# A change to a kernel

A Trainium2 kernel in raw Bass. Each change is traced through the code before it is run; then its result is given, and at the end why.

## The inputs

From the reference program:

~~~python
kernel_name = 'mk_perceiver_d2_seqx_r8_67aae6'
~~~

The reference program's inputs, by name, type and shape:

~~~text
x: float32 [1, 64, 128]
ctx_1024: float32 [1, 6272, 128]
mask_SxS2_ik0: int32 [64, 6272]
L0_xattn_W_q: float32 [128, 1024]
L0_xattn_W_k: float32 [128, 1024]
L0_xattn_W_v: float32 [128, 1024]
L0_xattn_W_o: float32 [1024, 128]
L0_attn_qkv: float32 [384, 128]
L0_attn_wo: float32 [128, 128]
L0_ffn_router_w: float32 [8, 128]
L0_ffn_gate_w: float32 [8, 512, 128]
L0_ffn_up_w: float32 [8, 512, 128]
L0_ffn_down_w: float32 [8, 128, 512]
L1_xattn_Wq: float32 [128, 1024]
L1_xattn_Wk: float32 [128, 1024]
L1_xattn_Wv: float32 [128, 1024]
L1_xattn_Wo: float32 [1024, 128]
L1_xattn_bo: float32 [128]
L1_attn_Wq: float32 [128, 128]
L1_attn_Wk: float32 [128, 128]
L1_attn_Wv: float32 [128, 128]
L1_attn_Wb: float32 [128, 4]
L1_attn_conv_w_q: float32 [128, 4]
L1_attn_conv_w_k: float32 [128, 4]
L1_attn_conv_w_v: float32 [128, 4]
L1_attn_fir_short_w: float32 [4, 32, 5]
L1_attn_fir_long_w: float32 [4, 32, 64]
L1_attn_mlp_w1: float32 [144, 128]
L1_attn_mlp_b1: float32 [128]
L1_attn_mlp_w2: float32 [128, 4]
L1_attn_mlp_b2: float32 [4]
L1_attn_logit_temp: float32 [1]
L1_attn_conv_res_logit: float32 [4]
L1_attn_rms_w: float32 [32]
L1_attn_Wo: float32 [128, 128]
L1_ffn_W_in: float32 [128, 512]
L1_ffn_b_in: float32 [512]
L1_ffn_W_out: float32 [512, 128]
L1_ffn_b_out: float32 [128]
~~~

## The kernel

This version passes the check below. Parts that the changes do not touch are left out, as marked.

~~~python
from contextlib import ExitStack
import numpy as np
import concourse.bass as bass
from concourse import mybir
P = 128
S = 64
D = 128
H = 16
DK = 64
PAIRS = H // 2
NK = 6272
KT = NK // P
CH = 7
TC = KT // CH
CK = TC * P
HALF = CK // 2
RT = H * S // P
EXPERTS = 8
FF = 512
FT = FF // P
AH, AD = 16, 8
DH, DD = 4, 32
FIR_S, FIR_L, TAPS = 5, 64, 4
ACT_TAPS = 16
QK_BANKS = ((0, 1), (2, 7))
DOWN_AT = [(6 + e // 4, e % 4 * D) for e in range(EXPERTS - 1)] + [(0, D)]
WARM = [0, 6, 6, 14, 6, 6]
FLOOR = 0.08
MASKED = -1e20
MASK_SLOTS = 5
NEVER = -1e30
LN_EPS = 1e-5
HALF_SCALE = 2.0 ** 15
CTX_SCALE = 2.0 ** 14
LEAD = 4
TURN_BANKS = ((4, 6), (5, 5))
PV_BANK = 7
ROUND = 12582912.0
ALU = mybir.AluOpType
ACT = mybir.ActivationFunctionType
AX = mybir.AxisListType.X
F32 = mybir.dt.float32
BF16 = mybir.dt.bfloat16
F16 = mybir.dt.float16
# ... lines 45 to 47 left out
CONST = {}
# ... lines 49 to 54 left out
CONST_W = _at
PARAM = {}
# ... lines 57 to 62 left out
PARAM_W = _at
def constants():
    t = np.zeros((P, CONST_W), np.float32)
    def put(name, value):
        a, b = CONST[name]
        t[:, a:b] = value
# ... lines 69 to 85 left out
def build(nc, dram):
    with ExitStack() as ctx:
        def sb(name, shape, dt=F32):
            return ctx.enter_context(nc.sbuf_tensor(name, shape, dt))
        sems = {}
        def sem(name):
            if name not in sems:
                sems[name] = ctx.enter_context(nc.semaphore(name))
            return sems[name]
        ps = ctx.enter_context(nc.psum_tensor("ps", [P, 8, 512], F32))
# ... lines 96 to 99 left out
        ctxT_parts = sb("ctxT_parts", [P, 2 * NK], F16)
        maskb = sb("maskb", [P, NK], BF16)
        ctxN_parts = ctxN[:].bitcast(F16)
        scale_diag = sb("scale_diag", [P, D])
        scale_rows = sb("scale_rows", [P, D])
        zero = sb("zero", [P, 1], BF16)
# ... lines 106 to 109 left out
        descale = sb("descale", [P, 2])
# ... lines 111 to 124 left out
        def ctxN_raw(c):
            at = NK + MASK_SLOTS * CK if c == 0 else (c - 1) * CK
            return moe[:, at:at + CK]
# ... lines 128 to 131 left out
        def C(name, rows=slice(0, P)):
            return cst[rows, CONST[name][0]:CONST[name][1]]
        def W(name, rows=slice(0, P)):
            return par[rows, PARAM[name][0]:PARAM[name][1]]
        ident = C("ident")
        regions = [[moe, EXPERTS * FF, 3 * EXPERTS * FF]]
        def late(rows, *shape):
            n = int(np.prod(shape))
            region = next(g for g in regions if g[2] - g[1] >= n)
            v = region[0][0:rows, region[1]:region[1] + n]
            region[1] += n
            return v.rearrange("p (a b) -> p a b", a=shape[0]) if len(shape) > 1 else v
        stats6 = sb("stats6", [P, 6])
        mv = sb("mv", [P, 2])
        veps = sb("veps", [P, 1])
        rstd = sb("rstd", [P, 1])
        xn = sb("xn", [P, D])
        xnT = sb("xnT", [P, P])
        GT_parts = sb("GT_parts", [P, 2, RT * P], F16)
        probs = sb("probs", [P, 4, CK])
        scrap = probs[:, 2:4, :].rearrange("p b k -> p (b k)")
        probsT = sb("probsT", [P, 2, CK])
        probsT_parts = probsT[:].rearrange("p b k -> p (b k)").bitcast(F16).rearrange("p (b h k) -> p b h k", b=2, h=2)
        negmax = sb("negmax", [P, (CH + 1) * RT])
        alpha = sb("alpha", [P, CH * RT])
        chunksum = sb("chunksum", [P, CH * RT])
        den = sb("den", [P, RT])
        rden = sb("rden", [P, RT])
        U = sb("U", [P, RT, D])
        GT = U
        UT = sb("UT", [P, RT, P])
        OT = sb("OT", [P, PAIRS, 2, S])
        QT = OT[:, 0:4, :, :].rearrange("p j a s -> p (j a) s")
        qk = probsT[:, 1, 0:2 * D]
        vblk = sb("vblk", [P, PAIRS, 2, AD])
        aqT = probsT[:, 1, 2 * D:3 * D]
        kexp = UT[:].rearrange("p r (a t) -> p (r a) t", a=2)
        sm = probs[:, 0, 0:8 * S].rearrange("p (h t) -> p h t", h=8)
# ... lines 170 to 172 left out
        PT = probsT[:, 0, 0:4 * P].rearrange("p (j c) -> p j c", j=4)
        rot1 = PT[:, 0:2, :].rearrange("p a b -> p (a b)")
        rot2 = PT[:, 2:4, :].rearrange("p a b -> p (a b)")
        o_s = sb("o_s", [S, D])
        oT = sb("oT", [P, 2, S])
        nlog = sb("nlog", [P, 1])
        eprob = sb("eprob", [P, EXPERTS])
        top8 = sb("top8", [P, 8])
        topi = sb("topi", [P, 8], U32)
        topf = sb("topf", [P, 8])
        chosen = sb("chosen", [P, 2, EXPERTS])
        rt16 = sb("rt16", [P, 2 * EXPERTS])
        pairsum = sb("pairsum", [P, 2])
        meanw = sb("meanw", [P, EXPERTS])
        coef = sb("coef", [P, EXPERTS])
        share = sb("share", [P, 3, EXPERTS])
        sg = probs[:, 0:2, 0:FT * S]
        hT = probsT[:, :, 0:FT * P].rearrange("p b (f a s) -> p b f a s", f=FT, a=2)
        o1 = late(P, D)
        o1T = late(P, P)
        qkv_pad = [sb(f"pad{i}", [P, TAPS - 1 + S]) for i in range(3)]
        cv = late(P, 3, S)
        vpad = sb("vpad", [P, FIR_L - 1 + S])
        qkc = late(P, 2, S)
        sq = late(P, 2 * S)
        nrm = late(P, 2 * S)
        rn = late(P, 2, S)
        qkh = late(P, 2, S)
        eb = late(P, S)
        beta = late(P, S)
        kbneg = late(P, S)
        R = late(P, S)
        Z = ctxN[:, 0:S * S].rearrange("p (g c) -> p g c", g=8)
# ... lines 206 to 240 left out
        A_MADE = {"rotated": 1, "kexp": 2, "probs": 3, "ocopied": 4, "oT": 5}
        A_GIVEN = {"qkv": 1, "turned": 2, "scores": 3, "pturned": 4, "out": 5, "oturned": 6, "y": 7}
        D_GIVEN = {"qkv": 1, "beta": 2, "norm": 3, "a": 4, "b": 12, "uturned": 13, "branches": 14, "sturned": 15,
                   "hidden": 16, "gate": 17, "mturned": 18, "y": 19}
        DMAS = {"x": 1, "cst": 1, "par": 1, "in0": 2, "out0": 2, "in1": 2, "out1": 2, "small_attn": 1, "experts": 3,
                "delta": 2, "ffn": 2}
        def loaded(eng, *names):
            for name in names:
                eng.wait_ge(sem("ld_" + name), 16 * DMAS[name])
        @block.sync
        def _(sp):
            def load(name, dst, src):
                sp.dma_start(dst, dram[src]).then_inc(sem("ld_" + name), 16)
            load("x", x[:], "x")
            load("cst", cst[:], "cst")
            def load_mask(c):
                keys, slot = slice(c * CK, (c + 1) * CK), c % MASK_SLOTS
                if c >= MASK_SLOTS:
                    sp.wait_ge(sem("mask_ready"), c - MASK_SLOTS + 1)
                for a in range(2):
                    sp.dma_start(mask_raw[a * S:(a + 1) * S, slot * CK:(slot + 1) * CK],
                                 dram["mask"][:, keys]).then_inc(sem(f"ld_rest{c}" if c else "ld_mask0"), 16)
            for c in range(CH):
                keys = slice(c * CK, (c + 1) * CK)
                sp.dma_start(ctxT_raw[:, keys], dram["ctxT"][:, keys]).then_inc(sem(f"ld_ctxT{c}"), 16)
                if c == 2:
                    load_mask(0)
            for c in range(CH):
                if c:
                    load_mask(c)
                    sp.wait_ge(sem("ctxT_ready"), c)
                sp.dma_start(ctxN_raw(c), dram["ctxN"][:, c * CK:(c + 1) * CK]).then_inc(sem(f"ld_rest{c}"), 16)
                if c == 0:
                    load("par", par[:], "par")
            for name, t, src in (("out0", wv, "wv0"), ("out0", wo, "wo0"), ("ffn", win, "win"), ("ffn", wout, "wout"),
                                 ("small_attn", a_w, "a_w"), ("delta", d_w, "d_w"), ("delta", w1s, "w1s")):
                load(name, t[:], src)
            sp.wait_ge(sem("ctxT_ready"), CH)
            sp.wait_ge(sem("mask_ready"), CH)
            sp.wait_ge(sem("ctx_parts"), CH)
            load("experts", gateT, "gateT")
            load("experts", upT, "upT")
            load("experts", downT, "downT")
            sp.wait_ge(sem("g_ready"), 2)
            load("in1", w_qT, "wqT1")
            load("in1", wkT[:], "wkT1")
            sp.wait_ge(sem("y_ready"), 1)
            load("out1", wv[:], "wv1")
            load("out1", wo[:], "wo1")
            sp.wait_ge(sem("result"), 1)
            sp.dma_start(dram["out"], out_s).then_inc(sem("stored"), 16)
            sp.wait_ge(sem("stored"), 16)
        def flash_pe(pe, L):
            base = L * CH * RT
            scores_ready, shifted, exp_done = sem("scores_ready"), sem("negmax_ready"), sem("exp_done")
            copied = [sem("copied_lo"), sem("copied_hi")]
            pv_done, u_added = sem("pv_done"), sem("u_added")
            def score(c, r, i):
                n, b, first = c * RT + r, r % 2, isinstance(c, int) and c == 0
                h, (g_part, c_part) = i // 3, ((0, 0), (0, 1), (1, 0))[i % 3]
                if i == 0:
                    if not (first and r < 2):
                        pe.wait_ge(shifted, base + n - 1)
                    if first and r == RT // 2:
                        pe.wait_ge(sem("g_copied"), 2 * L + 2)
                    if r == 0 and L == 0:
                        pe.wait_ge(sem("ctxT_ready"), c + 1)
                at, width = ((0, 4 * P), (4 * P, CK - 4 * P))[h]
                ins = pe.matmul(ps[:, 2 * b + h, 0:width], GT_parts[:, g_part, r * P:(r + 1) * P],
                                ctxT_parts[:, bass.ds(2 * c * CK + (c_part * CK + at), width)],
                                start=(i % 3 == 0), stop=(i % 3 == 2))
                if i == 5:
                    ins.then_inc(scores_ready, 1)
            def turn(c, r, k):
                n, first = c * RT + r, isinstance(c, int) and c == 0
                if k == 0:
                    pe.wait_ge(exp_done, base + n + 1)
                    if not (first and r < 2):
                        pe.wait_ge(copied[0], base + n - 1)
                if k == 4 and not (first and r == 0):
                    pe.wait_ge(copied[1], base + n)
                ins = pe.transpose(ps[:, TURN_BANKS[k // 4][r % 2], (k % 4) * P:(k % 4 + 1) * P],
                                   probs[:, r % 4, k * P:(k + 1) * P], ident)
                if k == 3:
                    ins.then_inc(sem("turned_lo"), 1)
                if k == TC - 1:
                    ins.then_inc(sem("turned_hi"), 1)
            def advance(scored, turned):
                for i in range(TC):
                    if scored and i < 6:
                        score(*scored, i)
                    if turned:
                        turn(*turned, i)
            def pv(c, r):
                n, b, first = c * RT + r, r % 2, isinstance(c, int) and c == 0
                if L == 0 and r == 0:
                    pe.wait_ge(sem("ctx_parts"), c + 1)
                if not (first and r == 0):
                    pe.wait_ge(u_added, base + n)
                parts = ctxN_parts[:, bass.ds(2 * c * CK, 2 * CK)]
                for p_part, c_part in ((0, 0), (0, 1), (1, 0)):
                    for k in range(TC):
                        if k % 4 == 0 and (p_part, c_part) == (0, 0):
                            pe.wait_ge(sem("uppers"), 2 * (base + n) + 1 + k // 4)
                        if k % 4 == 0 and p_part == 1:
                            pe.wait_ge(copied[k // 4], base + n + 1)
                        ins = pe.matmul(ps[:, PV_BANK, 0:D], probsT_parts[:, b, p_part, k * P:(k + 1) * P],
                                        parts[:, c_part * CK + k * D:c_part * CK + (k + 1) * D],
                                        start=(c_part == 0 and p_part == 0 and k == 0),
                                        stop=(p_part == 1 and k == TC - 1))
                ins.then_inc(pv_done, 1)
            def chunk(c, last=False):
                for r in range(RT):
                    ahead, turned = (c, r + LEAD), (c, r + 1)
                    if r + LEAD >= RT:
                        ahead = None if last else (c + 1, r + LEAD - RT)
                    if r == RT - 1:
                        turned = None if last else (c + 1, 0)
                    advance(ahead, turned)
                    pv(c, r)
# ... lines 361 to 369 left out
            chunk(CH - 1, last=True)
        def flash_act(act, L):
            base = L * CH * RT
            nm_ready, exp_done, pv_done = sem("negmax_ready"), sem("exp_done"), sem("pv_done")
            def exps(c, r):
                n = c * RT + r
                act.wait_ge(nm_ready, base + n + 1)
                new = negmax[:, bass.ds(n + RT, 1)]
                act.activation(alpha[:, bass.ds(n, 1)], negmax[:, bass.ds(n, 1)], ACT.Exp, bias=new, scale=-1.0)
                act.activation(probs[:, r % 4, :], probs[:, r % 4, :], ACT.Exp, bias=new, scale=-1.0,
                               accum_out=chunksum[:, bass.ds(n, 1)]).then_inc(exp_done, 1)
            def uppers(c, r):
                n, b, first = c * RT + r, r % 2, isinstance(c, int) and c == 0
                act.wait_ge(sem("turned_lo"), base + n + 1)
                if not (first and r < 2):
                    act.wait_ge(pv_done, base + n - 1)
                act.activation(probsT_parts[:, b, 0, 0:4 * P], ps[:, TURN_BANKS[0][b], :], ACT.Copy,
                               scale=HALF_SCALE).then_inc(sem("uppers"), 1)
                act.wait_ge(sem("turned_hi"), base + n + 1)
                act.activation(probsT_parts[:, b, 0, 4 * P:CK], ps[:, TURN_BANKS[1][b], 0:(TC - 4) * P], ACT.Copy,
                               scale=HALF_SCALE).then_inc(sem("uppers"), 1)
            def chunk(c, last=False):
                for r in range(RT):
                    if r + 2 < RT:
                        exps(c, r + 2)
                    elif not last:
                        exps(c + 1, r + 2 - RT)
                    if r + 1 < RT:
                        uppers(c, r + 1)
                    elif not last:
                        uppers(c + 1, 0)
            exps(0, 0)
            exps(0, 1)
            uppers(0, 0)
            chunk(0)
            with act.Fori(1, CH - 1) as c:
                chunk(c)
            chunk(CH - 1, last=True)
        def flash_dve(dve, L):
            base = L * CH * RT
            scores_ready, nm_ready = sem("scores_ready"), sem("negmax_ready")
            copied = [sem("copied_lo"), sem("copied_hi")]
            pv_done, u_added, den_added = sem("pv_done"), sem("u_added"), sem("den_added")
            def maximum(c, r):
                n, b = c * RT + r, r % 2
                dve.wait_ge(scores_ready, base + n + 1)
                if L == 0 and r == 0:
                    dve.wait_ge(sem("mask_ready"), c + 1)
                if n >= 4:
                    dve.wait_ge(sem("turned_hi"), base + n - 3)
                if n >= RT:
                    dve.wait_ge(nm_ready, base + n - RT + 1)
                if L == 0:
                    added = maskb[:, c * CK:(c + 1) * CK]
                else:
                    added = zero[:].broadcast_to([P, CK])
                scored = ps[:, 2 * b:2 * b + 2, :].rearrange("p h k -> p (h k)")[:, 0:CK]
                dve.tensor_tensor_reduce(out=probs[:, r % 4, :], in0=scored, in1=added, scale=descale[:, L:L + 1],
                                         scalar=negmax[:, n:n + 1], op0=ALU.add, op1=ALU.min,
                                         accum_out=negmax[:, n + RT:n + RT + 1]).then_inc(nm_ready, 1)
            def add(c, r):
                n = c * RT + r
                dve.wait_ge(sem("exp_done"), base + n + 1)
                if n >= RT:
                    dve.wait_ge(den_added, base + n - RT + 1)
                dve.scalar_tensor_tensor(den[:, r:r + 1], den[:, r:r + 1], alpha[:, n:n + 1],
                                         chunksum[:, n:n + 1], ALU.mult, ALU.add).then_inc(den_added, 1)
                dve.wait_ge(pv_done, base + n + 1)
                if n >= RT:
                    dve.wait_ge(u_added, base + n - RT + 1)
                dve.scalar_tensor_tensor(U[:, r, :], U[:, r, :], alpha[:, n:n + 1],
                                         ps[:, PV_BANK, 0:D], ALU.mult, ALU.add).then_inc(u_added, 1)
            def scale(r):
                dve.wait_ge(den_added, base + (CH - 1) * RT + r + 1)
                dve.reciprocal(rden[:, r:r + 1], den[:, r:r + 1]).then_inc(sem("den_inverted"), 1)
                dve.wait_ge(u_added, base + (CH - 1) * RT + r + 1)
                dve.wait_ge(sem("den_inverted"), L * RT + r + 1)
                dve.tensor_scalar(U[:, r, :], U[:, r, :], rden[:, r:r + 1], None, ALU.mult).then_inc(
                    sem("u_scaled"), 1)
            def lowers(c, r):
                n, b = c * RT + r, r % 2
                for part, (a, w) in enumerate(((0, 4 * P), (4 * P, CK - 4 * P))):
                    dve.wait_ge(sem("uppers"), 2 * (base + n) + part + 1)
                    dve.scalar_tensor_tensor(probsT_parts[:, b, 1, a:a + w], ps[:, TURN_BANKS[part][b], 0:w],
                                             HALF_SCALE, probsT_parts[:, b, 0, a:a + w], ALU.mult,
                                             ALU.subtract).then_inc(copied[part], 1)
            for r in range(3):
                maximum(0, r)
            for n in range(CH * RT):
                c, r = n // RT, n % RT
                lowers(c, r)
                if n > 0:
                    add((n - 1) // RT, (n - 1) % RT)
                if c == CH - 1 and r > 0:
                    scale(r - 1)
                if n + 3 < CH * RT:
                    maximum((n + 3) // RT, (n + 3) % RT)
            add(CH - 1, RT - 1)
            scale(RT - 1)
        def channel_max_dve(dve, chunks):
            for c in chunks:
                dve.wait_ge(sem(f"ld_ctxT{c}"), 16)
                dve.tensor_reduce(ch_amax[:, c:c + 1], ctxT_raw[:, c * CK:(c + 1) * CK], AX, ALU.max,
                                  apply_absolute_value=True).then_inc(sem("ch_max"), 1)
        def channel_scales_dve(dve, seq):
            whole = ch_amax[:, CH + 1:CH + 2]
            dve.wait_ge(sem("ch_max"), CH)
            dve.wait_ge(sem("zeroed"), 1)
            seq(dve.tensor_reduce(whole, ch_amax[:, 0:CH + 1], AX, ALU.max))
            seq(dve.tensor_scalar(whole.bitcast(I32), whole.bitcast(I32), 0x7F800000, None, ALU.bitwise_and))
            dve.tensor_scalar(ch_back[:], whole, 1.0 / (CTX_SCALE * HALF_SCALE), None,
                              ALU.mult).then_inc(sem("ch_back"), 1)
            seq(dve.reciprocal(ch_scale[:], whole))
            dve.tensor_scalar(ch_scale[:], ch_scale[:], CTX_SCALE, None, ALU.mult).then_inc(sem("ch_scale"), 1)
# ... lines 484 to 486 left out
        def ctxT_first_dve(dve, half):
            if half == 0:
                dve.wait_ge(sem("ctxT_upper"), 1)
            keys = slice(half * HALF, (half + 1) * HALF)
            dve.scalar_tensor_tensor(ctxT_parts[:, CK + half * HALF:CK + (half + 1) * HALF], ctxT_raw[:, keys],
                                     ch_scale[:], ctxT_parts[:, keys], ALU.mult,
                                     ALU.subtract).then_inc(sem("ctxT_ready" if half else "ctxT_lower"), 1)
        def bound_dve(dve, seq, L, total):
            b = bound[:, L, :]
            seq(dve.tensor_copy(b[:, 0:3], total))
            if L == 0:
                seq(dve.tensor_scalar(b[:, 3:4], b[:, 0:1], b[:, 1:2], b[:, 2:3], ALU.mult, ALU.mult))
            else:
                seq(dve.tensor_tensor(b[:, 1:2], b[:, 1:2], b[:, 2:3], ALU.add))
                seq(dve.tensor_scalar(b[:, 3:4], b[:, 0:1], b[:, 1:2], float(D), ALU.mult, ALU.mult))
            dve.tensor_scalar(b[:, 3:4], b[:, 3:4], 2.0 ** -60, 3e38, ALU.max, ALU.min).then_inc(sem("bound"), 1)
        def scale_g_dve(dve, seq, L):
            b = bound[:, L, :]
            dve.wait_ge(sem("bound_root"), L + 1)
            seq(dve.tensor_scalar(b[:, 4:5].bitcast(I32), b[:, 4:5].bitcast(I32), 0x7F800000, None, ALU.bitwise_and))
            seq(dve.tensor_scalar(g_scale[:, L:L + 1], b[:, 4:5], ch_back[:], HALF_SCALE, ALU.mult, ALU.mult))
            return b[:, 4:5]
        def descale_dve(dve, seq, L, kappa):
            seq(dve.reciprocal(descale[:, L:L + 1], kappa))
            seq(dve.tensor_scalar(descale[:, L:L + 1], descale[:, L:L + 1], -(DK ** -0.5), None, ALU.mult))
        def bound_pool(pool, L):
            pool.wait_ge(sem("bound"), L + 1)
            pool.tensor_tensor(bound[:, L, 4:5], bound[:, L, 3:4], C("power"), ALU.pow).then_inc(sem("bound_root"), 1)
        def norm_dve(dve, seq, i):
            seq(dve.bn_stats(stats6[:], x[:]))
            seq(dve.bn_aggr(mv[:], stats6[:]))
            dve.tensor_scalar(veps[:], mv[:, 1:2], LN_EPS, None, ALU.add).then_inc(sem("ln_var"), 1)
            dve.wait_ge(sem("ln_rstd"), i + 1)
            dve.tensor_scalar(xn[:], x[:], mv[:, 0:1], rstd[:], ALU.subtract, ALU.mult).then_inc(sem("ln_xn"), 1)
            dve.wait_ge(sem("ln_turned"), i + 1)
            dve.tensor_copy(xnT[:], ps[:, 7, 0:P]).then_inc(sem("ln_xnT"), 1)
            dve.wait_ge(sem("ln_xnT"), i + 1)
        def norm_pool(pool, i):
            pool.wait_ge(sem("ln_var"), i + 1)
            pool.tensor_tensor(rstd[:], veps[:], C("power"), ALU.pow).then_inc(sem("ln_rstd"), 1)
        def stay_warm(pe, bank, k):
            for _ in range(k):
                pe.matmul(ps[:, bank, 0:P], ident, ident, start=True, stop=True)
        def norm_pe(pe, i):
            if i:
                stay_warm(pe, 2, WARM[i])
            pe.wait_ge(sem("ln_xn"), i + 1)
            pe.transpose(ps[:, 7, 0:P], xn[:], ident).then_inc(sem("ln_turned"), 1)
            stay_warm(pe, 2, 2)
        def fold_q_pe(pe, i, src):
            if i == 0:
                for j in range(PAIRS):
                    ins = pe.matmul(ps[:, j // 4, j % 4 * S:(j % 4 + 1) * S], wq[:, j * P:(j + 1) * P], src[:, 0:S],
                                    start=True, stop=True)
                ins.then_inc(sem("q_ready"), 1)
                stay_warm(pe, 6, 5)
                pe.wait_ge(sem("q_copied"), 2)
            for par_ in range(2):
                rows = slice(par_ * DK, (par_ + 1) * DK)
                if i == 0 and par_ == 1:
                    pe.wait_ge(sem("squares"), 2)
                    pe.matmul(ps[:, 7, 2 * D:2 * D + 3], C("ones"), squares[:, 0:3], start=True,
                              stop=True).then_inc(sem("bound_summed"), 1)
                for j in range(PAIRS):
                    out = ps[:, 4 + par_, j * S:(j + 1) * S]
                    if i == 0:
                        ins = pe.matmul(out, wkT[rows, j, :], QT[rows, j, :], start=True, stop=True)
                    else:
                        ins = pe.matmul(out, w_qk[par_][:, j, :], src[:, 0:S], start=True, stop=True)
                ins.then_inc(sem("g_ready"), 1)
        def fold_weights_pe(pe):
            for par_ in range(2):
                rows = slice(par_ * DK, (par_ + 1) * DK)
                for j in range(PAIRS):
                    ins = pe.matmul(ps[:, QK_BANKS[par_][j // 4], j % 4 * D:(j % 4 + 1) * D], w_qT[rows, j, :],
                                    wkT[rows, j, :], start=True, stop=True)
            ins.then_inc(sem("w_folded"), 1)
        def fold_weights_act(act):
            act.wait_ge(sem("w_folded"), 1)
            for par_ in range(2):
                for half in range(2):
                    ins = act.copy(w_qk[par_][:, 4 * half:4 * half + 4, :].rearrange("p j d -> p (j d)"),
                                   ps[:, QK_BANKS[par_][half], :])
            ins.then_inc(sem("w_qk_ready"), 1)
# ... lines 571 to 587 left out
                    sem("g_copied"), 1)
# ... lines 589 to 599 left out
                                         GT_parts[:, 0, cols], ALU.mult, ALU.subtract).then_inc(sem("g_copied"), 1)
# ... lines 601 to 604 left out
        def fold_q_act(act, i):
            if i == 0:
                loaded(act, "in0")
                act.activation(scrap[:, 0:PAIRS * D], wkT[:].rearrange("p j d -> p (j d)"), ACT.Square,
                               accum_out=squares[:, 0:1])
                act.wait_ge(sem("q_ready"), 1)
                act.copy(QT[:, 4:8, :].rearrange("p j s -> p (j s)"), ps[:, 1, 0:4 * S]).then_inc(
                    sem("q_copied"), 1)
                act.wait_ge(sem("q_copied"), 2)
                act.activation(scrap[:, PAIRS * D:PAIRS * D + PAIRS * S], QT.rearrange("p j s -> p (j s)"), ACT.Square,
                               accum_out=squares[:, 1:2]).then_inc(sem("squares"), 1)
                act.wait_ge(sem("ch_scale"), 1)
                act.activation(ctxT_parts[:, 0:CK], ctxT_raw[:, 0:CK], ACT.Copy,
                               scale=ch_scale[:]).then_inc(sem("ctxT_upper"), 1)
            act.wait_ge(sem("g_ready"), 2 * i + 2)
            if i == 2:
                act.copy(GT[:, 4:8, :].rearrange("p r c -> p (r c)"), ps[:, 5, :]).then_inc(sem("g_upper"), 1)
                return
            act.wait_ge(sem("g_scaled"), i + 1)
            act.activation(GT_parts[:, 0, 4 * P:8 * P], ps[:, 5, :], ACT.Copy,
                           scale=g_scale[:, i:i + 1]).then_inc(sem("g_upper"), 1)
        def project_pe(pe, L, i):
            stay_warm(pe, 6, 4)
            pe.wait_ge(sem("ut_copied"), 2 * i + 2)
            for j in range(PAIRS):
                for par_ in range(2):
                    h, g = 2 * j + par_, par_ * PAIRS + j
                    ins = pe.matmul(ps[par_ * DK:(par_ + 1) * DK, 2 - j // 4, j % 4 * S:(j % 4 + 1) * S],
                                    wv[:, h * DK:(h + 1) * DK], UT[:, g // 2, (g % 2) * S:(g % 2 + 1) * S],
                                    start=True, stop=True)
                if j % (PAIRS // 2) == PAIRS // 2 - 1:
                    ins.then_inc(sem("o_ready"), 1)
            stay_warm(pe, 6, 1)
            for j in range(PAIRS):
                if j == 0:
                    pe.wait_ge(sem("o_copied"), i + 1)
                if j == PAIRS // 2:
                    pe.wait_ge(sem("o_copied_act"), i + 1)
                ins = pe.matmul(ps[:, 3, 0:D], OT[:, j, :, :].rearrange("p a s -> p (a s)"), wo[:, j, :],
                                start=(j == 0), stop=(j == PAIRS - 1))
            ins.then_inc(sem("y_ready"), 1)
        def output_half(half):
            js = slice(half * PAIRS // 2, (half + 1) * PAIRS // 2)
            return OT[:, js, :, :], (ps[:, 2 - half, 0:4 * S].rearrange("p (j s) -> p j s", j=4).unsqueeze(2)
                                     .broadcast_to([P, PAIRS // 2, 2, S]))
        def project_dve(dve, i):
            dve.wait_ge(sem("o_ready"), 2 * i + 1)
            dve.tensor_copy(*output_half(0)).then_inc(sem("o_copied"), 1)
            dve.wait_ge(sem("y_ready"), i + 1)
        def project_act(act, i):
            act.wait_ge(sem("o_ready"), 2 * i + 2)
            act.copy(*output_half(1)).then_inc(sem("o_copied_act"), 1)
        def turn_u_pe(pe, L):
            for r in range(RT):
                pe.wait_ge(sem("u_scaled"), L * RT + r + 1)
                ins = pe.transpose(ps[:, r // 4, (r % 4) * P:(r % 4 + 1) * P], U[:, r, :], ident)
                if r % 4 == 3:
                    ins.then_inc(sem("u_turned"), 1)
        def turn_u_dve(dve, seq, L):
            dve.wait_ge(sem("u_turned"), 2 * L + 1)
            ut, src = UT[:, 0:4, :].rearrange("p r c -> p (r c)"), ps[:, 0, :]
            dve.wait_ge(sem("ch_back"), 1)
            dve.tensor_scalar(ut, src, ch_back[:], None, ALU.mult).then_inc(sem("ut_copied"), 1)
        def turn_u_act(act, L):
            act.wait_ge(sem("u_turned"), 2 * L + 2)
            ut, src = UT[:, 4:8, :].rearrange("p r c -> p (r c)"), ps[:, 1, :]
            act.wait_ge(sem("ch_back"), 1)
            act.activation(ut, src, ACT.Copy, scale=ch_back[:]).then_inc(sem("ut_copied"), 1)
        def windows(padded, taps):
            v = padded[:]
            return bass.AP(tensor=v.tensor, offset=v.offset, ap=[list(v.ap[0]), [1, S], [1, taps]])
        def key_products(eng, g):
            w = S - 8 * g
            return eng.tensor_tensor(Z[:, g, 0:8 * w].rearrange("p (t u) -> p t u", t=8),
                                     qkh[:, 1, 8 * g:8 * g + 8].unsqueeze(2).broadcast_to([P, 8, w]),
                                     kbneg[:, 8 * g:].unsqueeze(1).broadcast_to([P, 8, w]), ALU.mult)
        @block.tensor
        def _(pe):
# ... lines 683 to 692 left out
            stay_warm(pe, 6, 4)
            pe.wait_ge(sem("g_copied"), 1)
            flash_pe(pe, 0)
            turn_u_pe(pe, 0)
# ... lines 697 to 715 left out
            stay_warm(pe, 6, 8)
            pe.wait_ge(sem("a_made"), A_MADE["probs"])
            for j in range(4):
                ins = pe.transpose(ps[:, 4, j * P:(j + 1) * P], sm[:, 2 * j:2 * j + 2, :].rearrange("p a t -> p (a t)"),
# ... lines 720 to 739 left out
            def gate_up(e):
                b = e % 2
                if e >= 2:
                    pe.wait_ge(sem("m_h"), e - 1)
                for w, bank in ((gateT, 2 + b), (upT, 4 + b)):
                    for f in range(FT):
                        ins = pe.matmul(ps[:, bank, f * S:(f + 1) * S], w[:, (e * FT + f) * P:(e * FT + f + 1) * P],
                                        xnT[:, 0:S], start=True, stop=True)
                    ins.then_inc(sem("m_gate" if bank < 4 else "m_up"), 1)
            def down(e):
                pe.wait_ge(sem("m_h"), e + 1)
                for f in range(FT):
                    ins = pe.matmul(ps[:, DOWN_AT[e][0], DOWN_AT[e][1]:DOWN_AT[e][1] + D],
                                    hT[:, e % 2, f, :, :].rearrange("p a s -> p (a s)"), downT[:, e * FT + f, :],
                                    start=(f == 0), stop=(f == FT - 1))
                ins.then_inc(sem("m_down"), 1)
            gate_up(0)
            gate_up(1)
            pe.wait_ge(sem("squares"), 3)
            pe.matmul(ps[:, 1, 2 * D:2 * D + 3], C("ones"), squares[:, 2:5], start=True, stop=True)
            pe.wait_ge(sem("m_chosen"), 1)
            pe.matmul(ps[:, 1, 0:2 * EXPERTS], C("ones", slice(0, S)), rt16[0:S, :], start=True,
                      stop=True).then_inc(sem("m_counts"), 1)
            for e in range(2, EXPERTS):
                down(e - 2)
                gate_up(e)
            down(EXPERTS - 2)
            down(EXPERTS - 1)
            norm_pe(pe, 3)
            pe.wait_ge(sem("ln_xnT"), 4)
            fold_q_pe(pe, 1, xnT)
            pe.wait_ge(sem("g_copied"), 3)
            flash_pe(pe, 1)
            turn_u_pe(pe, 1)
            loaded(pe, "out1")
            project_pe(pe, 1, 1)
            stay_warm(pe, 6, 3)
            pe.wait_ge(sem("o1_ready"), 1)
            pe.transpose(ps[:, 7, 0:P], o1, ident).then_inc(sem("o1_turned"), 1)
            stay_warm(pe, 6, 2)
            pe.wait_ge(sem("o1T_ready"), 1)
            fold_q_pe(pe, 2, o1T)
            stay_warm(pe, 6, 1)
            pe.wait_ge(sem("g_copied"), 5)
            for r in range(RT):
                if r == RT // 2:
                    pe.wait_ge(sem("g_upper"), 3)
                ins = pe.matmul(ps[:, 3, r * S:(r + 1) * S], GT[:, r, :], o1T[:, 0:S], start=True, stop=True)
# ... lines 788 to 885 left out
        def _(pool):
            steps = [0]
            def pseq(ins):
                steps[0] += 1
                ins.then_inc(sem("pool_step"), 1)
                pool.wait_ge(sem("pool_step"), steps[0])
# ... lines 892 to 901 left out
            def mask(c):
                keys, slot = slice(c * CK, (c + 1) * CK), c % MASK_SLOTS
                pool.tensor_scalar(maskb[:, keys], mask_raw[:, slot * CK:(slot + 1) * CK], 0.0, MASKED,
                                   ALU.is_equal, ALU.mult).then_inc(sem("mask_ready"), 1)
            def ctxN_split(c):
                raw = ctxN_raw(c).rearrange("p (k d) -> p k d", d=D)
                pseq(pool.tensor_tensor(raw, raw, scale_rows[:].unsqueeze(1).broadcast_to([P, TC, D]), ALU.mult))
                upper, lower = (ctxN_parts[:, (2 * c + i) * CK:(2 * c + i + 1) * CK] for i in range(2))
                pseq(pool.tensor_copy(upper, ctxN_raw(c)))
                pool.tensor_tensor(lower, ctxN_raw(c), upper, ALU.subtract).then_inc(sem("ctx_parts"), 1)
            def ctxT_split(c):
                raw = ctxT_raw[:, c * CK:(c + 1) * CK]
                pseq(pool.tensor_tensor(raw, raw, ch_scale[:].broadcast_to([P, CK]), ALU.mult))
                upper, lower = (ctxT_parts[:, (2 * c + i) * CK:(2 * c + i + 1) * CK] for i in range(2))
                pseq(pool.tensor_copy(upper, raw))
                pool.tensor_tensor(lower, raw, upper, ALU.subtract).then_inc(sem("ctxT_ready"), 1)
# ... lines 918 to 929 left out
            for i in range(1, 5):
                if i == 3:
                    pool.wait_ge(sem("u_turned"), 2)
                    pool.memset(den[:], 0.0).then_inc(sem("cleared"), 1)
                    pool.memset(U[:], 0.0).then_inc(sem("cleared"), 1)
                if i == 3:
# ... lines 936 to 973 left out
        def _(act):
            steps = [0]
            def seq(ins):
                steps[0] += 1
                ins.then_inc(sem("act_step"), 1)
                act.wait_ge(sem("act_step"), steps[0])
            act.dma_start(wq[:], dram["wq0"]).then_inc(sem("ld_in0"), 16)
            act.dma_start(wkT[:], dram["wkT0"]).then_inc(sem("ld_in0"), 16)
# ... lines 982 to 986 left out
            act.wait_ge(sem("a_shifted"), 1)
            act.activation(sm, sm2, ACT.Exp, scale=float(1.0 / np.sqrt(AD))).then_inc(sem("a_exp"), 1)
            act.wait_ge(sem("a_given"), A_GIVEN["pturned"])
            act.copy(PT.rearrange("p j c -> p (j c)"), ps[:, 4, :]).then_inc(sem("a_pcopied"), 1)
# ... lines 991 to 993 left out
            seq(act.activation(tmpp[:, 1:2], tmpp[:, 0:1], ACT.Exp, scale=-1.0))
            act.activation(sres[:, 1, :], W("res"), ACT.Exp, scale=-1.0).then_inc(sem("d_eres"), 1)
            act.activation(tmpp[:, 2:3], tmpp[:, 1:2], ACT.Ln, bias=1.0).then_inc(sem("d_ln"), 1)
            act.wait_ge(sem("w_qk_ready"), 1)
            seq(act.activation(scrap[:, 0:PAIRS * D], wq[:], ACT.Square, accum_out=squares[:, 3:4]))
            act.activation(scrap[:, 0:PAIRS * D], wkT[:].rearrange("p j d -> p (j d)"), ACT.Square,
                           accum_out=squares[:, 4:5]).then_inc(sem("squares"), 1)
            act.wait_ge(sem("m_nlog"), 1)
            act.activation(eprob[:], ps[:, 0, 0:EXPERTS], ACT.Exp, bias=nlog[:]).then_inc(sem("m_exp"), 1)
            for e in range(EXPERTS):
                act.wait_ge(sem("m_gate"), e + 1)
                if e >= 2:
                    act.wait_ge(sem("m_h"), e - 1)
                act.activation(sg[:, e % 2, :], ps[:, 2 + e % 2, 0:FT * S], ACT.Silu).then_inc(sem("m_silu"), 1)
            fold_q_act(act, 1)
            flash_act(act, 1)
            turn_u_act(act, 1)
            project_act(act, 1)
            fold_q_act(act, 2)
            act.wait_ge(sem("b_shifted"), 1)
            act.activation(sm, sm2, ACT.Exp, scale=DK ** -0.5).then_inc(sem("b_exp"), 1)
            act.wait_ge(sem("b_pturned"), 1)
            act.copy(PT.rearrange("p j c -> p (j c)"), ps[:, 4, :]).then_inc(sem("b_pcopied"), 1)
            act.wait_ge(sem("b_u"), 2)
            act.copy(UT[:].rearrange("p (j a) c -> p j a c", a=2)[:, :, 1, :],
                     ps[:, 1, :].rearrange("p (j c) -> p j c", j=4)).then_inc(sem("ut_copied"), 1)
            project_act(act, 2)
            act.wait_ge(sem("d_given"), D_GIVEN["beta"])
            act.activation(eb, ps[:, 1, 0:S], ACT.Exp, scale=-1.0).then_inc(sem("d_eb"), 1)
            act.wait_ge(sem("d_conv"), 1)
            act.activation(qkc, cv[:, 0:2, :], ACT.Silu).then_inc(sem("d_qk"), 1)
# ... lines 1025 to 1029 left out
            for k in range(FIR_S):
                a = PARAM["fir_s"][0] + k
                act.activation(short[:, k, :], vpad[:, FIR_L - FIR_S + k:FIR_L - FIR_S + k + S], ACT.Copy,
                               scale=par[:, a:a + 1]).then_inc(sem("d_taps"), 1)
            for k in range(FIR_L - ACT_TAPS, FIR_L):
                a = PARAM["fir_l"][0] + k
                act.activation(firp[:, :, k], vpad[:, k:k + S], ACT.Copy,
                               scale=par[:, a:a + 1]).then_inc(sem("d_taps"), 1)
            act.wait_ge(sem("d_given"), D_GIVEN["b"])
            act.copy(Bm, ps[0:S, 0, 0:DH * S].rearrange("p (h t) -> p h t", h=DH)).then_inc(sem("d_bcopied"), 1)
# ... lines 1040 to 1045 left out
            act.activation(hg.rearrange("p h t -> p (h t)"), ps[:, 4, 0:DH * S], ACT.Gelu,
                           bias=W("b1")).then_inc(sem("d_gelu"), 1)
            act.wait_ge(sem("d_gshift"), 1)
            act.activation(gsm[:], gsm[:], ACT.Exp, scale=rtemp[0:S, :]).then_inc(sem("d_gexp"), 1)
            for f in range(FT):
                if f == 0:
# ... lines 1052 to 1056 left out
        def _(dve):
            steps = [0]
            def seq(ins):
                steps[0] += 1
                ins.then_inc(sem("dve_step"), 1)
                dve.wait_ge(sem("dve_step"), steps[0])
            loaded(dve, "x", "cst")
            norm_dve(dve, seq, 0)
# ... lines 1065 to 1092 left out
            def shift(name):
                seq(dve.tensor_reduce(smx[:], sm2, AX, ALU.max))
                dve.tensor_tensor(sm2, sm2, smx[:].unsqueeze(2).broadcast_to([P, 8, S]),
                                  ALU.subtract).then_inc(sem(name), 1)
            def normalise(exp_name, name):
                dve.wait_ge(sem(exp_name), 1)
                seq(dve.tensor_reduce(ssum[:], sm, AX, ALU.add))
                seq(dve.reciprocal(smx[:], ssum[:]))
                dve.tensor_tensor(sm, sm, smx[:].unsqueeze(2).broadcast_to([P, 8, S]),
                                  ALU.mult).then_inc(sem(name), 1)
# ... lines 1103 to 1127 left out
            def hidden(e):
                dve.wait_ge(sem("m_up"), e + 1)
                dve.wait_ge(sem("m_silu"), e + 1)
                if e >= 2:
                    dve.wait_ge(sem("m_down"), e - 1)
                for a in range(2):
                    ins = dve.tensor_tensor(hT[:, e % 2, :, a, :], sg[:, e % 2, :].rearrange("p (f s) -> p f s", f=FT),
                                            ps[:, 4 + e % 2, 0:FT * S].rearrange("p (f s) -> p f s", f=FT), ALU.mult)
                ins.then_inc(sem("m_h"), 1)
# ... lines 1137 to 1144 left out
            def add_experts(es, done):
                dve.wait_ge(sem("m_down"), done)
                for e in es:
                    bank, col = DOWN_AT[e]
                    seq(dve.scalar_tensor_tensor(x[:], ps[:, bank, col:col + D], coef[:, e:e + 1], x[:], ALU.mult,
                                                 ALU.add))
# ... lines 1151 to 1158 left out
            seq(dve.tensor_scalar(wsc[:, 0, :], wsc[:, 0, :], 127.0, None, ALU.mult))
            dve.reciprocal(wsc[:, 1, :], wsc[:, 0, :]).then_inc(sem("f_scales"), 1)
            hidden(6)
            dve.wait_ge(sem("d_eres"), 1)
            seq(dve.tensor_scalar(sres[:, 1, :], sres[:, 1, :], 1.0, None, ALU.add))
            seq(dve.reciprocal(sres[:, 2, :], sres[:, 1, :]))
            dve.wait_ge(sem("d_ln"), 1)
            seq(dve.scalar_tensor_tensor(tmpp[:, 3:4], W("temp"), 0.0, tmpp[:, 2:3], ALU.max, ALU.add))
            seq(dve.tensor_scalar(tmpp[:, 3:4], tmpp[:, 3:4], 1e-6, None, ALU.add))
            seq(dve.reciprocal(rtemp[:], tmpp[:, 3:4]))
            add_experts(range(0, 3), 4)
            hidden(7)
            add_experts(range(3, 4), 4)
            add_experts(range(4, 7), 7)
            add_experts(range(7, 8), 8)
            norm_dve(dve, seq, 3)
            fold_q_dve(dve, seq, 1)
            seq(dve.tensor_tensor(o1, xn[:], W("bo"), ALU.add))
            seq(dve.tensor_tensor(x[:], x[:], W("bo"), ALU.add))
            dve.wait_ge(sem("cleared"), 5)
            dve.wait_ge(sem("zeroed"), 1)
            flash_dve(dve, 1)
            turn_u_dve(dve, seq, 1)
            project_dve(dve, 1)
            dve.tensor_tensor(o1, o1, ps[:, 3, 0:D], ALU.add).then_inc(sem("o1_ready"), 1)
            dve.wait_ge(sem("o1_turned"), 1)
            dve.tensor_copy(o1T, ps[:, 7, 0:P]).then_inc(sem("o1T_ready"), 1)
            fold_q_dve(dve, seq, 2)
            dve.wait_ge(sem("b_scores"), 1)
            sc = ps[:, 3, :].rearrange("p (h t) -> p h t", h=8)
            seq(dve.tensor_reduce(smx[:], sc, AX, ALU.max))
            dve.tensor_tensor(sm2, sc, smx[:].unsqueeze(2).broadcast_to([P, 8, S]),
                              ALU.subtract).then_inc(sem("b_shifted"), 1)
            dve.wait_ge(sem("f_wturned"), 1)
            dve.tensor_copy(winq.rearrange("p f c -> p (f c)"), ps[:, 5, :]).then_inc(sem("f_wcopied"), 1)
            normalise("b_exp", "b_probs")
            dve.wait_ge(sem("b_u"), 1)
# ... lines 1196 to 1253 left out
            def stat(k):
                return st[:, :, :, k].rearrange("p h b -> p b h")
            def m16(k):
                return mom[:, k, :].rearrange("p (b h) -> p b h", b=4)
# ... lines 1258 to 1326 left out
def kernel(**inputs):
# ... lines 1328 to 1330 left out
    def rows(name, width):
        return np.broadcast_to(a[name].reshape(1, width), (P, width))
    par = {
# ... lines 1334 to 1336 left out
        "rms_w": np.tile(rows("L1_attn_rms_w", DD), (1, DH)), "bo": rows("L1_xattn_bo", D),
# ... lines 1338 to 1341 left out
    def tiles(w):
        return w.reshape(-1, P, w.shape[1]).transpose(1, 0, 2)
# ... lines 1344 to 1368 left out
    for name, v in arrays.items():
        v = np.ascontiguousarray(v)
        feed[f"in_{name}"] = v
        dram[name] = nc.dram_tensor(f"in_{name}", v.shape, mybir.dt.from_np(v.dtype), kind="ExternalInput").ap()
    dram["out"] = nc.dram_tensor("out", (S, D), F32, kind="ExternalOutput").ap()
# ... lines 1374 to 1377 left out
~~~

## The check

Each version is built for the chip and then run in the instruction-level simulator with its race detector on. The run must end, and the outputs must be finite and agree with the reference within bounds. A version can fail by a data race, a semaphore race, a deadlock, NaN or inf, wrong values, a read of memory that it has not written, or a refusal by the build. The simulator fills memory that was never written with NaN and refuses most reads of bytes that still belong to an earlier tile.

## Change 1, to the kernel above

~~~diff
--- before.py
+++ after.py
@@ -150,8 +150,9 @@
         GT_parts = sb("GT_parts", [P, 2, RT * P], F16)
         probs = sb("probs", [P, 4, CK])
         scrap = probs[:, 2:4, :].rearrange("p b k -> p (b k)")
-        probsT = sb("probsT", [P, 2, CK])
-        probsT_parts = probsT[:].rearrange("p b k -> p (b k)").bitcast(F16).rearrange("p (b h k) -> p b h k", b=2, h=2)
+        probsT = sb("probsT", [P, 4, CK])
+        halves = sb("halves", [P, 4, 2, CK], F16)
+        probsT_parts = probsT[:].rearrange("p b k -> p (b k)").bitcast(F16).rearrange("p (b h k) -> p b h k", b=4, h=2)
         negmax = sb("negmax", [P, (CH + 1) * RT])
         alpha = sb("alpha", [P, CH * RT])
         chunksum = sb("chunksum", [P, CH * RT])
@@ -187,7 +188,7 @@
         coef = sb("coef", [P, EXPERTS])
         share = sb("share", [P, 3, EXPERTS])
         sg = probs[:, 0:2, 0:FT * S]
-        hT = probsT[:, :, 0:FT * P].rearrange("p b (f a s) -> p b f a s", f=FT, a=2)
+        hT = probsT[:, 0:2, 0:FT * P].rearrange("p b (f a s) -> p b f a s", f=FT, a=2)
         o1 = late(P, D)
         o1T = late(P, P)
         qkv_pad = [sb(f"pad{i}", [P, TAPS - 1 + S]) for i in range(3)]
@@ -287,6 +288,13 @@
             sp.wait_ge(sem("y_ready"), 1)
             load("out1", wv[:], "wv1")
             load("out1", wo[:], "wo1")
+            for n in range(CH * RT):
+                sp.wait_ge(sem("lower_done"), n + 1)
+                if n >= 4:
+                    sp.wait_ge(sem("pv_done"), CH * RT + n - 3)
+                sp.dma_start_transpose(probsT_parts[:, n % 4, :, :].rearrange("p h (k r) -> p (h k) r", r=P),
+                                       halves[:, n % 4, :, :].rearrange("p h k -> p (h k)")).then_inc(
+                    sem(f"turned_dma{n % 4}"), 16)
             sp.wait_ge(sem("result"), 1)
             sp.dma_start(dram["out"], out_s).then_inc(sem("stored"), 16)
             sp.wait_ge(sem("stored"), 16)
@@ -465,6 +473,106 @@
                 if n + 3 < CH * RT:
                     maximum((n + 3) // RT, (n + 3) % RT)
             add(CH - 1, RT - 1)
+            scale(RT - 1)
+        def second_pe(pe):
+            base, steps = CH * RT, CH * RT
+            def score(n):
+                c, r, b = n // RT, n % RT, n % 2
+                if n >= 2:
+                    pe.wait_ge(sem("negmax_ready"), base + n - 1)
+                if n == RT // 2:
+                    pe.wait_ge(sem("g_copied"), 4)
+                for h, (at, width) in enumerate(((0, 4 * P), (4 * P, CK - 4 * P))):
+                    for g_part, c_part in ((0, 0), (0, 1), (1, 0)):
+                        keys = 2 * c * CK + c_part * CK + at
+                        ins = pe.matmul(ps[:, 2 * b + h, 0:width], GT_parts[:, g_part, r * P:(r + 1) * P],
+                                        ctxT_parts[:, keys:keys + width], start=(g_part == 0 and c_part == 0),
+                                        stop=(g_part == 1))
+                ins.then_inc(sem("scores_ready"), 1)
+            def pv(n):
+                c, b = n // RT, n % 4
+                pe.wait_ge(sem(f"turned_dma{n % 4}"), 16 * (n // 4 + 1))
+                if n >= 2:
+                    pe.wait_ge(sem("u_added"), base + n - 1)
+                for p_part, c_part in ((0, 0), (0, 1), (1, 0)):
+                    for k in range(TC):
+                        at = 2 * c * CK + c_part * CK + k * D
+                        ins = pe.matmul(ps[:, 6 + n % 2, 0:D], probsT_parts[:, b, p_part, k * P:(k + 1) * P],
+                                        ctxN_parts[:, at:at + D], start=(p_part == 0 and c_part == 0 and k == 0),
+                                        stop=(p_part == 1 and k == TC - 1))
+                ins.then_inc(sem("pv_done"), 1)
+            score(0)
+            score(1)
+            for i in range(steps + 3):
+                if i + 2 < steps:
+                    score(i + 2)
+                if i >= 3:
+                    pv(i - 3)
+        def second_act(act):
+            base, steps = CH * RT, CH * RT
+            def exps(n):
+                act.wait_ge(sem("negmax_ready"), base + n + 1)
+                new = negmax[:, n + RT:n + RT + 1]
+                act.activation(alpha[:, n:n + 1], negmax[:, n:n + 1], ACT.Exp, bias=new, scale=-1.0)
+                act.activation(probs[:, n % 4, :], probs[:, n % 4, :], ACT.Exp, bias=new, scale=-1.0,
+                               accum_out=chunksum[:, n:n + 1]).then_inc(sem("exp_done"), 1)
+            def upper(n):
+                act.wait_ge(sem("exp_done"), base + n + 1)
+                if n >= 4:
+                    act.wait_ge(sem(f"turned_dma{n % 4}"), 16 * (n // 4))
+                act.activation(halves[:, n % 4, 0, :], probs[:, n % 4, :], ACT.Copy,
+                               scale=HALF_SCALE).then_inc(sem("upper_done"), 1)
+            for i in range(steps + 1):
+                if i < steps:
+                    exps(i)
+                if i >= 1:
+                    upper(i - 1)
+        def second_dve(dve):
+            base, steps = CH * RT, CH * RT
+            def maximum(n):
+                b = n % 2
+                dve.wait_ge(sem("scores_ready"), base + n + 1)
+                if n >= 4:
+                    dve.wait_ge(sem("lower_done"), n - 3)
+                if n >= RT:
+                    dve.wait_ge(sem("negmax_ready"), base + n - RT + 1)
+                scored = ps[:, 2 * b:2 * b + 2, :].rearrange("p h k -> p (h k)")[:, 0:CK]
+                dve.tensor_tensor_reduce(out=probs[:, n % 4, :], in0=scored, in1=zero[:].broadcast_to([P, CK]),
+                                         scale=descale[:, 1:2], scalar=negmax[:, n:n + 1], op0=ALU.add, op1=ALU.min,
+                                         accum_out=negmax[:, n + RT:n + RT + 1]).then_inc(sem("negmax_ready"), 1)
+            def lower(n):
+                dve.wait_ge(sem("upper_done"), n + 1)
+                dve.scalar_tensor_tensor(halves[:, n % 4, 1, :], probs[:, n % 4, :], HALF_SCALE, halves[:, n % 4, 0, :],
+                                         ALU.mult, ALU.subtract).then_inc(sem("lower_done"), 1)
+            def add(n):
+                r = n % RT
+                dve.wait_ge(sem("exp_done"), base + n + 1)
+                if n >= RT:
+                    dve.wait_ge(sem("den_added"), base + n - RT + 1)
+                dve.scalar_tensor_tensor(den[:, r:r + 1], den[:, r:r + 1], alpha[:, n:n + 1], chunksum[:, n:n + 1],
+                                         ALU.mult, ALU.add).then_inc(sem("den_added"), 1)
+                dve.wait_ge(sem("pv_done"), base + n + 1)
+                if n >= RT:
+                    dve.wait_ge(sem("u_added"), base + n - RT + 1)
+                dve.scalar_tensor_tensor(U[:, r, :], U[:, r, :], alpha[:, n:n + 1], ps[:, 6 + n % 2, 0:D],
+                                         ALU.mult, ALU.add).then_inc(sem("u_added"), 1)
+            def scale(r):
+                dve.wait_ge(sem("den_added"), base + (CH - 1) * RT + r + 1)
+                dve.reciprocal(rden[:, r:r + 1], den[:, r:r + 1]).then_inc(sem("den_inverted"), 1)
+                dve.wait_ge(sem("u_added"), base + (CH - 1) * RT + r + 1)
+                dve.wait_ge(sem("den_inverted"), RT + r + 1)
+                dve.tensor_scalar(U[:, r, :], U[:, r, :], rden[:, r:r + 1], None, ALU.mult).then_inc(
+                    sem("u_scaled"), 1)
+            maximum(0)
+            for i in range(steps + 4):
+                if i + 1 < steps:
+                    maximum(i + 1)
+                if 1 <= i <= steps:
+                    lower(i - 1)
+                if i >= 4:
+                    add(i - 4)
+                    if i - 4 > (CH - 1) * RT:
+                        scale((i - 5) % RT)
             scale(RT - 1)
         def channel_max_dve(dve, chunks):
             for c in chunks:
@@ -769,7 +877,7 @@
             pe.wait_ge(sem("ln_xnT"), 4)
             fold_q_pe(pe, 1, xnT)
             pe.wait_ge(sem("g_copied"), 3)
-            flash_pe(pe, 1)
+            second_pe(pe)
             turn_u_pe(pe, 1)
             loaded(pe, "out1")
             project_pe(pe, 1, 1)
@@ -1006,7 +1114,7 @@
                     act.wait_ge(sem("m_h"), e - 1)
                 act.activation(sg[:, e % 2, :], ps[:, 2 + e % 2, 0:FT * S], ACT.Silu).then_inc(sem("m_silu"), 1)
             fold_q_act(act, 1)
-            flash_act(act, 1)
+            second_act(act)
             turn_u_act(act, 1)
             project_act(act, 1)
             fold_q_act(act, 2)
@@ -1177,7 +1285,7 @@
             seq(dve.tensor_tensor(x[:], x[:], W("bo"), ALU.add))
             dve.wait_ge(sem("cleared"), 5)
             dve.wait_ge(sem("zeroed"), 1)
-            flash_dve(dve, 1)
+            second_dve(dve)
             turn_u_dve(dve, seq, 1)
             project_dve(dve, 1)
             dve.tensor_tensor(o1, o1, ps[:, 3, 0:D], ALU.add).then_inc(sem("o1_ready"), 1)
~~~

### Trace

1. Hunks in order.
 - Buffers: `probsT` grows from [P,2,896] to [P,4,896] fp32, `halves` [P,4,2,896] F16 is new, and `probsT_parts` is recut with b=4.
 - `hT` is cut from `probsT[:, 0:2]`.
 - SP gains a 56-trip loop of `dma_start_transpose` from `halves` to `probsT_parts`, with semaphores `lower_done`, `pv_done` and `turned_dma0..3`.
 - `second_pe`, `second_act` and `second_dve` are new. They use score banks 0-3, PV banks 6 and 7, and the new semaphore `upper_done`.
 - Three call sites replace `flash_*(…, 1)`.

2. Views. `probsT` flat is 4·896 = 3584 fp32, or 7168 F16, which equals b·h·k = 4·2·896. Slot b of `probsT_parts` is exactly `probsT[:, b, :]`. Layer 0 uses slots 0 and 1 only, and its addresses keep their stride. `qk`, `aqT`, `PT` and `rot1` index slots 0 and 1, unchanged. `hT` needs FT·P = 512 of 896 per slot, so the shape holds.

3. Space. Growth is 7168 + 14336 = 21504 bytes per partition. Many allocations lie in omitted lines, so the total cannot be formed. The visible large ones (`maskb` 12544, `ctxT_parts` 25088, `probs` 14336) do not decide it. This stays a residual risk of refusal.

4. Is the transpose legal? The Trainium skill's DMA page requires HWDGE, an SBUF destination, a 2-byte dtype, partitions in multiples of 16 and 32-byte alignment. SP issues it, the data are F16 and there are 128 partitions. Each slot is 2·896·2 = 3584 bytes, a multiple of 32. The input is [128, 1792]. The output "p h (k r) -> p (h k) r" is [128, 14, 128], whose h and k merge because k·r is contiguous (7·128 = 896). A block transpose gives out[p, j, r] = in[r, 128j+p], so block j = 7·p_part + k holds keys by queries. That is the layout `pv` reads with `probsT_parts[:, b, p_part, k * P:(k + 1) * P]`. The page also warns about two transposing streams; the printed code has only SP's, and a transpose beside plain loads such as `out1` needs nothing.

5. Does the DMA read finished halves? `sp.wait_ge(sem("lower_done"), n + 1)` follows `lower(n)`, which itself waited `upper_done` n+1. Both halves have landed. At n=0 the value is 1; at n=55 it is 56.

6. Could a DMA overwrite a slot PE still reads? For n=4, SP waits `pv_done` ≥ 56+1, which is `pv(0)`; n=55 waits 56+52 = 108, `pv(51)`. Layer 0 contributes exactly 56 increments. For n=0 and 1 the slots formerly held `hT`. The last `down` is awaited by DVE in `add_experts(range(7, 8), 8)`, ahead of `second_dve`, and the DMA follows `lower`. Closed.

7. Can completions of two DMAs mix on one semaphore? DMA n+4 shares `turned_dma{n%4}` but is issued only after `pv(n)`, which waited for 16·(n//4+1). One is in flight per semaphore, as the DMA page asks. `pv(0)` waits 16, `pv(27)` waits 112 on slot 3, and `pv(55)` waits 224.

8. Reuse of `halves`. `upper(4)` waits `turned_dma0` ≥ 16, so DMA 0 has finished. `lower(4)` follows `upper_done` 5, hence DMA 0 too. `upper(55)` waits 16·13 = 208 on slot 3: DMA 51. No gap.

9. Reuse of `probs`. `maximum(4)` waits `lower_done` 1, so both readers of slot 0 (`upper(0)` and `lower(0)`) are done. `exps(n)` waits `negmax_ready` 56+n+1, and `upper(n)` waits `exp_done` 56+n+1 although it is on the same engine. The first four writes overlie `sg` and `scrap`. DVE read `sg` in `hidden`. The ACT write of `scrap` for the squares of `wq` and `wkT` signals `squares`, which PE awaits before its later expert work, and DVE then waits for that work. Ordered.

10. Score banks. `score(n)` uses banks 2b and 2b+1. `score(2)` waits `negmax_ready` 57, `maximum(0)`; `score(55)` waits 110, `maximum(53)`. At n=0 and 1 the former readers of banks 0-3 are behind the printed `g_copied` 3 wait. `score(4)` waits `g_copied` 4 for the upper half of `GT_parts`, the value `flash_pe(1)` used. `fold_q_dve` is partly left out; its call is unchanged.

11. PV banks. `pv(2)` rewrites bank 6 after `u_added` 57, `add(0)`. `pv(0)` and `pv(1)` follow the DVE chain through the transpose, past the expert reads of banks 6 and 7 and the `xnT` copy. The flags start at (0,0,k=0) and stop at the last k of p_part 1, with one group per bank. No collision appears.

12. Does the pipeline stop? At DVE trip i, `maximum(i+1)` needs `score(i+1)` and `lower(i-3)`. `lower(i-1)` needs ACT trip i, whose `exps(i)` needs `maximum(i)` from DVE trip i-1, and whose `upper(i-1)` needs DMA i-5. `add(i-4)` needs `pv(i-4)` at PE trip i-1; that follows `score(i+1)`, which needs `maximum(i-1)`, and DMA i-4, which needs `lower(i-4)` and `pv(i-8)`. Each dependency points backward. For i=4: `maximum(5)`, `lower(3)`, then `add(0)`, whose `pv(0)` sits at PE trip 3 behind `score(5)`, needing `maximum(3)` from DVE trip 2. It runs.

13. Tails. ACT ends with `upper(55)` at i=56, DVE does `lower(55)` at i=56, PE does `pv(55)` at i=58, and DVE does `add(55)` at i=59. `scale((i - 5) % RT)` runs for i=53..59 as r=0..6, then `scale(RT - 1)`. Thus `u_scaled` reaches 16, as `turn_u_pe(pe, 1)` needs. `stay_warm(pe, 6, 4)` follows all eight, and `scale(7)` waited `u_added` 112, so bank 6 is read out.

14. Removed increments. Layer 1 no longer advances `uppers`, `copied_*`, `turned_lo` or `turned_hi`. The printed waits on them sit in `flash_*`, now called only for layer 0. Omitted lines cannot be checked.

15. Values. The exponentials are at most about 1, so 2^15 times them fits F16. Splitting before transposing gives the same upper and lower numbers. `alpha` and `chunksum` precede `exp_done`, and `den`, `U` and `negmax` keep the `RT`-distance waits.

16. Weighing. No ordering or value fault was found. The riskiest new access is the DMA's overwrite of a `probsT` slot, closed by `sp.wait_ge(sem("pv_done"), CH * RT + n - 3)`. What remains is a refusal over SBUF space or over the three-dimensional transpose operand. The forecast is a pass.

Verdict before the run: it passes the check (chance of passing: 76 in 100).

### Result

The version passed the check. It also gave the right result on a Trainium2 chip.

## Why change 1 passed

A near version failed with a semaphore race:

~~~text
SemaphoreRace: PE (I-1923) waits for semaphore $131 turned_dma >= 16, which can be met by SP (I-111) (incremented it to 16) and also by SP (I-113) (incremented it to 32): on hardware the wait may pass after either.
~~~

From that version to this one:

~~~diff
--- before.py
+++ after.py
@@ -295,5 +295,5 @@
                 sp.dma_start_transpose(probsT_parts[:, n % 4, :, :].rearrange("p h (k r) -> p (h k) r", r=P),
                                        halves[:, n % 4, :, :].rearrange("p h k -> p (h k)")).then_inc(
-                    sem("turned_dma"), 16)
+                    sem(f"turned_dma{n % 4}"), 16)
             sp.wait_ge(sem("result"), 1)
             sp.dma_start(dram["out"], out_s).then_inc(sem("stored"), 16)
@@ -492,5 +492,5 @@
             def pv(n):
                 c, b = n // RT, n % 4
-                pe.wait_ge(sem("turned_dma"), 16 * (n + 1))
+                pe.wait_ge(sem(f"turned_dma{n % 4}"), 16 * (n // 4 + 1))
                 if n >= 2:
                     pe.wait_ge(sem("u_added"), base + n - 1)
@@ -520,5 +520,5 @@
                 act.wait_ge(sem("exp_done"), base + n + 1)
                 if n >= 4:
-                    act.wait_ge(sem("turned_dma"), 16 * (n - 3))
+                    act.wait_ge(sem(f"turned_dma{n % 4}"), 16 * (n // 4))
                 act.activation(halves[:, n % 4, 0, :], probs[:, n % 4, :], ACT.Copy,
                                scale=HALF_SCALE).then_inc(sem("upper_done"), 1)
~~~

The easiest place to break was the completion count of the transposes. For n = 0 to 3 the SP loop waits only on `lower_done`, so up to four DMAs are in flight at once. In the near version all of them raised one `turned_dma`, and `pv(0)` waited for 16. The message says that this wait can be met by SP (I-111) or by SP (I-113); these are likely DMA 0 and DMA 1. The message decides this as a semaphore race. The Trainium skill's DMA page gives the same rule: two DMAs in flight that share one semaphore can fill each other's count.

This version uses `sem(f"turned_dma{n % 4}")`. DMA n+4 raises the same semaphore as DMA n, but SP issues it only after `pv_done` reaches 56 + n + 1, that is after `pv(n)`, which itself waited for `16 * (n // 4 + 1)`. One DMA is therefore in flight per semaphore. `upper(n)` waits for `16 * (n // 4)`, which only DMA n-4 can complete, since DMA n needs `upper(n)` through `lower_done`. The version passed the check and was right on the chip. The near version on a chip: not run.

The trace in hindsight. The forecast was right. Step 7 decided it: it counted one transpose in flight per semaphore, with `pv(0)` at 16, `pv(27)` at 112 and `pv(55)` at 224, and these recount. Step 3 could form no space total and step 14 could not check omitted waits; step 10 rested partly on the left-out part of `fold_q_dve`. Step 4 showed the slot size a multiple of 32 but not the start of `probsT`. The result settles the doubts of step 16: the build accepted the space and the three-dimensional transpose operand.

To carry over. When a loop keeps several DMAs in flight and each is waited for by itself, check that each waited count can be reached only by the intended DMA: one semaphore per slot, and the slot's next DMA issued only after the waiter of the previous one, or after the previous one's full completion count.
